# A change to a kernel

A Trainium2 kernel in raw Bass. Each change is traced through the code before it is run; then its result is given, and at the end why.

## The inputs

From the reference program:

~~~python
kernel_name = 'mk_lm_tower_d2_tok_ids512_r4_09aa1a'
~~~

The reference program's inputs, by name, type and shape:

~~~text
x: int32 [4, 512]
L0_tok_glove_tab: float32 [25000, 75]
L0_tok_fast_tab: float32 [25000, 75]
L0_tok_levy_tab: float32 [25000, 75]
L0_tok_W_glove: float32 [128, 75]
L0_tok_b_glove: float32 [128]
L0_tok_W_fast: float32 [128, 75]
L0_tok_b_fast: float32 [128]
L0_tok_W_levy: float32 [128, 75]
L0_tok_b_levy: float32 [128]
L0_tok_gW1_glove: float32 [10, 75]
L0_tok_gb1_glove: float32 [10]
L0_tok_gW2_glove: float32 [1, 10]
L0_tok_gb2_glove: float32 [1]
L0_tok_gW1_fast: float32 [10, 75]
L0_tok_gb1_fast: float32 [10]
L0_tok_gW2_fast: float32 [1, 10]
L0_tok_gb2_fast: float32 [1]
L0_tok_gW1_levy: float32 [10, 75]
L0_tok_gb1_levy: float32 [10]
L0_tok_gW2_levy: float32 [1, 10]
L0_tok_gb2_levy: float32 [1]
L0_attn_qkv_w: float32 [128, 384]
L0_attn_qkv_b: float32 [384]
L0_attn_ln_g: float32 [128]
L0_attn_ln_b: float32 [128]
L0_attn_out_w: float32 [128, 128]
L0_attn_out_b: float32 [128]
L0_ffn_gfc1_w: float32 [128, 128]
L0_ffn_gfc1_b: float32 [128]
L0_ffn_gfc2_w: float32 [8, 128]
L0_ffn_gfc2_b: float32 [8]
L0_ffn_W1: float32 [512, 128]
L0_ffn_b1: float32 [512]
L0_ffn_W2: float32 [128, 512]
L0_ffn_b2: float32 [128]
L0_ffn_ln_g: float32 [128]
L0_ffn_ln_b: float32 [128]
L0_ffn_tv_W1: float32 [8, 512, 128]
L0_ffn_tv_b1: float32 [8, 512]
L0_ffn_tv_W2: float32 [8, 128, 512]
L0_ffn_tv_b2: float32 [8, 128]
L0_ffn_tv_ln_g: float32 [8, 128]
L0_ffn_tv_ln_b: float32 [8, 128]
L1_attn_gamma: float32 [128]
L1_attn_w_qkv: float32 [128, 1536]
L1_attn_b_qkv: float32 [1536]
L1_attn_w_a: float32 [128, 512]
L1_attn_b_a: float32 [512]
L1_attn_w_out: float32 [512, 128]
L1_attn_b_out: float32 [128]
L1_ffn_gate_w: float32 [128, 8]
L1_ffn_w1: float32 [8, 128, 512]
L1_ffn_b1: float32 [8, 512]
L1_ffn_w2: float32 [8, 512, 128]
L1_ffn_b2: float32 [8, 128]
L1_ffn_ln_g: float32 [128]
L1_ffn_ln_b: float32 [128]
~~~

## The kernel

This version passes the check below. Parts that the changes do not touch are left out, as marked.

~~~python
from contextlib import ExitStack
import concourse.bass as bass
from concourse import mybir
ALU = mybir.AluOpType
ACT = mybir.ActivationFunctionType
F32 = mybir.dt.float32
I32 = mybir.dt.int32
X = mybir.AxisListType.X
HALF_PI = 1.5707963267948966
LN_EXP, TANH_SIN, GELU = "natural_log_exp_and_others", "silu_and_others", "gelu_and_others"
P = 128
B, S, D = 4, 512, 128
T = S // P
# ... lines 14 to 17 left out
E, FF = 8, 512
FC = FF // P
J = P // E
HEADS1, HD1 = 8, 64
# ... lines 22 to 27 stand in the diff
FILL = (9, 9, 9, 8, 8)
FILL_W = 3 * XW
PHASES = ((2, 17), (B - 1, 22))
NT = tuple(n for b, n in PHASES)
# ... lines 32 to 43 left out
LN_INV_MAX = 18.420680743952367
STEPS = {
# ... lines 46 to 57 left out
    "C.pe": ["trc", "trs", "kv", "o0", "o1"],
    "C.act": ["qc", "qs"],
    "C.dve": ["kv0", "kv1", "km0", "km1", "den0", "den1", "z", "o0", "o1"],
# ... lines 61 to 82 left out
    "F.dvee": ["e%d" % p for p in range(PAIRS)],
    "F.dves": [x % p for p in range(PAIRS) for x in ("sum%d", "cut%d")],
    "F.dveq": [x % p for p in range(PAIRS) for x in ("q%d", "k%d")],
    "F.pool": ["hb"],
    "F.pe": ["tr"],
    "F.pea": ["a%d" % p for p in range(PAIRS)],
    "F.pev": ["v%d" % t for t in range(T)],
    "F.peq": [x % p for p in range(PAIRS) for x in ("q%d", "k%d")],
    "F.act": ["xT"],
    "F.acte": ["e%d" % p for p in range(PAIRS)],
# ... lines 93 to 101 stand in the diff
    "S.act2": ["s"],
    "G.dve": ["m0", "m1"],
    "G.dve2": ["h"],
    "I.dve": ["st%d" % t for t in range(T)] + ["mv%d" % t for t in range(T)] + ["ve", "vv"] + ["y%d" % t for t in range(T)]
    + ["s1", "s2"] + ["max", "sub", "den", "rden", "p"] + ["top%d" % t for t in range(T)]
    + ["at%d" % t for t in range(T)] + ["is0", "is1"],
# ... lines 108 to 112 left out
    "R.dve": ["m", "w", "xw"] + ["c%d" % t for t in range(T)] + ["rk", "at", "pk", "pr", "pi"],
# ... lines 114 to 119 left out
    "K.dve2": ["y"],
    "K.dve": ["w1"],
    "K.pe": ["up"],
    "K.pe2": ["down"],
# ... lines 124 to 127 left out
    "J.dve2": ["h0", "h1"],
# ... lines 129 to 186 left out
def lm_tower(nc, a, out):
    xs = nc.dram_tensor("dealt", (ROWS, XW), F32, kind="Internal").ap()
    yo = nc.dram_tensor("experts_out", (2 * B * S, D), F32, kind="Internal").ap()
    ctx = ExitStack()
    with ctx:
        def sb(name, shape, dt=F32):
            return ctx.enter_context(nc.sbuf_tensor(name, shape, dt))
# ... lines 194 to 198 left out
        def wait(eng, step, b):
            if b >= 0:
                eng.wait_ge(sem[step.rsplit(".", 1)[0]], count(step, b))
# ... lines 202 to 204 left out
        def did(ins, step, b):
            name = step.rsplit(".", 1)[0]
            emitted[name] = emitted.get(name, 0) + 1
            assert emitted[name] == count(step, b), (step, b, emitted[name])
            ins.then_inc(sem[name], 1)
        def carve(arena, size):
            used = [0]
            def take(shape):
                n = 1
                for k in shape[1:]:
                    n *= k
                view = arena[0:shape[0], used[0]:used[0] + n]
                used[0] += n
                assert used[0] <= size, used[0]
                if len(shape) == 3:
                    view = view.rearrange("p (a b) -> p a b", a=shape[1])
                elif len(shape) == 4:
                    view = view.rearrange("p (a b c) -> p a b c", a=shape[1], b=shape[2])
                return view
            take.used = used
            return take
# ... lines 226 to 228 left out
        def few(name, shape, dt=F32):
            view = place_few(shape)
            return view if dt == F32 else view.bitcast(dt)
# ... lines 232 to 237 left out
        take = carve(arena1, SIZE1)
        e_in = [take([P, T, TABLES * DIM]) for i in range(B)]
        e_sc = [take([P, T, ES]) for i in range(2)]
        e_pr = take([P, T, TABLES * DIM])
        eT1 = [take([P, S]) for i in range(2)]
        eT2 = [take([ES - P, S]) for i in range(2)]
        ht = sb("ht", [P, FC, S])
        w1m = sb("w1m", [P, FF])
        w2m = sb("w2m", [P, FF])
        wide = sb("wide", [P, D])
        junk = ht[:, 0, :]
# ... lines 249 to 255 stand in the diff
        hid = [ht[:, i, :] for i in range(DEEP)]
        rt = few("rt", [P, 4, T, E])
        goal = [few("goal%d" % i, [P, 2, T], I32) for i in range(B)]
        spot = few("spot", [P, T, E])
# ... lines 260 to 267 left out
        before = few("before", [P, B * T + 1, E])
# ... lines 269 to 277 left out
        la = sb("la", [P, PAIRS, S])
        take = carve(la[:].rearrange("p a b -> p (a b)"), PAIRS * S)
        gw1 = take([GATE_H, TABLES, DIM + 1])
        gw2 = take([GATE_H, TABLES])
        gw2b = take([GATE_H, TABLES, P])
        wtok1 = take([P, D])
        wtok2 = take([ES - P, D])
        lnr = take([E + 1, 2 * D])
        lnco = take([E + 1, P])
        gatev = take([P, TABLES, DIM + 1])
# ... lines 288 to 323 left out
        xT_f = sb("xT_f", [P, S])
        mean = xT_f[:, 0:P]
# ... lines 326 to 350 left out
        vv = sb("vv", [P, T, HEADS1 * HD1])
        lb = sb("lb", [P, PAIRS, S])
        kk, qq = la, lb
        yg = [x.rearrange("p (t k c) -> p t k c", k=2, t=T) for x in (
            qkv[:].rearrange("p t c -> p (t c)")[:, 0:2 * T * D], vv[:].rearrange("p t c -> p (t c)")[:, 0:2 * T * D],
# ... lines 356 to 362 stand in the diff
        rw1 = big[:, 0:E * FF].rearrange("p (e f) -> p e f", e=E)
        rw2 = big[:, E * FF:].rearrange("p (e f) -> p e f", e=E)
        ej, ejn = (x[:].rearrange("p t c -> p (t c)")[:, T * XW:T * XW + max(NT) * 2 * E].rearrange("p (n e) -> p n e", e=2 * E)
# ... lines 366 to 394 left out
        full = rank[:, 2 * P + E:2 * P + E + 2 * E + 1]
        number = rank[:, 2 * P + E + 2 * E + 1:]
        wq = sb("wq", [P, 4 * 512])
        cols = wq[:, 0:S]
        wo1 = sb("wo1", [P, PAIRS, D])
        bq1 = few("bq1", [P, 3, PAIRS])
        nba = few("nba", [P, PAIRS])
        bv1 = sb("bv1", [P, HEADS1 * HD1])
# ... lines 403 to 409 stand in the diff
        eb1 = few("eb1", [P, E, FC])
        eb2 = sb("eb2", [E, D])
        b2e = sb("b2e", [P, E * D])
        rix = few("rix", [P, T, E], mybir.dt.uint32)
        r1 = few("r1", [P, 4, T])
        one = few("one", [P, 1])
        eps = few("eps", [P, 1])
        bank = [ctx.enter_context(nc.psum_tensor("bank%d" % i, [P, S], F32)) for i in range(8)]
        READ = {"T.tr1": "T.act.eT1", "T.tr2": "T.act.eT2", "T.h": "T.acth.h", "T.xT": "T.act.xT",
                "C.trc": "C.act.qc", "C.trs": "C.act.qs", "C.kv": "C.dve.km1", "C.o0": "C.dve.o0",
# ... lines 420 to 426 stand in the diff
        READ.update({"F.a%d" % p: "F.acte.e%d" % p for p in range(PAIRS)})
        READ.update({"F.v%d" % t: "F.dvev.v%d" % t for t in range(T)})
        READ.update({"F.q%d" % p: "F.dveq.q%d" % p for p in range(PAIRS)})
        READ.update({"F.k%d" % p: "F.dveq.k%d" % p for p in range(PAIRS)})
        READ.update({"A.qkv%d" % t: "A.dve.qkv%d" % t for t in range(T)})
        GROUPS = {("T", 3): ["tr1", "tr2"], ("T", 5): ["xT"], ("T", 7): ["h"],
                  ("A", 2): ["qkv%d" % t for t in range(T)],
                  ("C", 0): ["trc", "trs", "kv"], ("C", 2): ["o0", "o1"], ("O", 2): ["tr"], ("O", 4): ["out"],
# ... lines 435 to 441 stand in the diff
            GROUPS["F", 7 + 8 * p] = ["a%d" % p]
            GROUPS["F", 13 + 8 * p] = ["q%d" % p, "k%d" % p]
        def turns(engine):
# ... lines 445 to 449 left out
        ring = [g for s, b, ph in turns("pe") for g in [(s + "." + x, b) for x in GROUPS.get((s, ph), [])]
                if g[0] != "G.tr" or b % T < T - 1]
        for i, (g, b) in enumerate(ring):
            place[g, b] = (bank[i % RING], ring[i - RING] if i >= RING else None)
        def room(pe, g, b):
            at, last = place[g, b]
            if last:
                wait(pe, READ[last[0]], state(last[1]) if last[0] == "G.tr" else last[1])
            else:
                pe.wait_ge(s_banks, 2)
                pe.wait_ge(s_made, 2)
            return at
        def of(g, b):
            return place[g, b][0]
# ... lines 464 to 489 left out
        s_xg = [ctx.enter_context(nc.semaphore("s_xg%d" % q)) for q in range(len(BATCHES))]
        s_yo = [ctx.enter_context(nc.semaphore("s_yo%d" % q)) for q in range(len(BATCHES))]
        s_ew = [ctx.enter_context(nc.semaphore("s_ew%d" % e)) for e in range(E)]
# ... lines 493 to 498 stand in the diff
            for section, b, ph in turns(engine):
                programs[section](b, ph)
        @block.sync
        def _(sp):
# ... lines 503 to 516 left out
            for dst, src in ((wq, a["wq"]), (wo1, a["wo1"]), (bq1, a["bq1"]), (bv1, row("bv1", HEADS1 * HD1)),
                             (bo1, row("bo1", D)), (gam, a["gam"]), (causal, a["causal"])):
                sp.dma_start(dst[:], src).then_inc(s_w2, 16)
            for dst, src in ((gate, a["gate"]), (lngb1, a["lngb1"]), (eb1, a["eb1"]), (eb2, a["eb2"]), (rank, a["rank"]), (ids, a["ids"]),
                             (b2e, a["eb2"].rearrange("e d -> (e d)").rearrange("(o n) -> o n", o=1).to_broadcast([P, E * D]))):
# ... lines 522 to 524 left out
            part = xs.rearrange("r c -> (r c)").rearrange("(p k j) -> p k j", p=P, j=FILL_W)
            for i, n in enumerate(FILL):
                k = sum(FILL[:i])
                sp.dma_start(part[:, k:k + n, :], ones.unsqueeze(1).to_broadcast([P, n, FILL_W])).then_inc(s_zero, 16)
            sp.dma_start(yo.rearrange("(b p x) d -> b p x d", b=B, p=P)[B - 1], zeros.unsqueeze(1).to_broadcast([P, 2 * T, D]))\
              .then_inc(s_zero, 16)
            def section_X(q, ph):
# ... lines 532 to 539 left out
                if FIRST[f] + j == LATE:
                    wait(sp, "F.pea.a%d" % (PAIRS - 1), B - 1)
                    wait(sp, "F.pev.v%d" % (T - 1), B - 1)
                    wait(sp, "F.peq.k%d" % (PAIRS - 1), B - 1)
                    sp.dma_start(cols, row("cols", S)).then_inc(s_cols, 16)
                for t in range(j, j + m):
                    at = sp.value_load(off[f][0:1, t:t + 1], min_val=0, max_val=E * CAP)
                    sp.dma_start(tiles(f, t, 1)[:, 0, :], xs[bass.ds(at, P), :]).then_inc(s_xg[q], 16)
            def section_M(b, ph):
                if b == 0:
# ... lines 550 to 553 left out
                    wait(sp, "G.pe3.out", B * T - 1)
# ... lines 555 to 560 left out
            def section_U(b, ph):
                if b < B - 1:
                    wait(sp, "Y.dve.h1", b)
                    part = slice(0, T)
                else:
                    wait(sp, "J.dve2.h%d" % ph, 0)
                    part = slice(ph * T // 2, (ph + 1) * T // 2)
                sp.dma_start(out[b * S:(b + 1) * S, :].rearrange("(t p) d -> p t d", p=P)[:, part],
                             h[:, b * T:(b + 1) * T, :][:, part]).then_inc(s_out, 16)
# ... lines 570 to 572 left out
        def _(pool):
            def gather(b):
                for t in range(T):
                    pool.indirect_dma_start(
                        e_in[b][:, t, :], None, a["tables"],
                        bass.IndirectOffsetOnAxis(ap=idx[:, b * T + t:b * T + t + 1], axis=0)).then_inc(s_gather[b], 16)
# ... lines 579 to 653 left out
            def section_I(b, ph):
                i = b % 2
                if ph == 1:
                    wait(pool, "I.dve.vv", b)
# ... lines 658 to 669 left out
            def section_W(n, ph):
                f, j = OF_TILE[n]
                wait(pool, "K.dve2.y", n)
                at = tiles(f, j, 1)[:, 0, :]
# ... lines 674 to 679 left out
        def _(pe):
# ... lines 681 to 729 left out
            def section_C(b, ph):
# ... lines 731 to 747 left out
                if ph == 2:
                    for n in range(2):
# ... lines 750 to 752 left out
                        for j in range(2):
                            t = 2 * n + j
                            at = p[:, j * (D + HEADS0):(j + 1) * (D + HEADS0)]
# ... lines 756 to 758 left out
            def section_O(b, ph):
                i = b % 2
                if ph == 2:
                    p = room(pe, "O.tr", b)
                    wait(pe, "C.dve.o1", b)
# ... lines 764 to 782 left out
            def section_H(b, ph):
# ... lines 784 to 794 left out
                if ph in (4, 6):
# ... lines 796 to 798 left out
                    for r in range(2):
                        for c in range(4):
                            last = pe.matmul(p[2 * J * c:2 * J * (c + 1), :], selg[i][:, r, :], w[:, 2 * c + r, :],
                                             start=(r == 0), stop=(r == 1), skip_group_check=True)
                    did(last, "H.pe." + name, b)
                if ph == 4:
                    p = room(pe, "H.b", b)
# ... lines 806 to 809 left out
            def section_E(b, ph):
                if ph < 2:
                    for c in (2 * ph, 2 * ph + 1):
                        p = room(pe, "E.up%d" % c, b)
                        wait(pe, "H.dve.b1", b)
                        did(pe.matmul(p[:], w1m[:, c * P:(c + 1) * P], xT_d[:], start=True, stop=True), "E.pe.up%d" % c, b)
                if ph == 3:
                    p = room(pe, "E.down", b)
                    wait(pe, "H.dve.w2", b)
                    for c in range(FC):
                        wait(pe, "E.act.ht%d" % c, b)
                        for t in range(T):
                            last = pe.matmul(p[:, t * P:(t + 1) * P], ht[:, c, t * P:(t + 1) * P],
                                             w2m[:, c * D:(c + 1) * D], start=(c == 0 and t == 0), stop=(c == FC - 1),
                                             skip_group_check=True)
                    did(last, "E.pe.down", b)
            def section_F(b, ph):
                i = b % 2
                if ph == 3:
                    p = room(pe, "F.tr", b)
# ... lines 830 to 833 left out
                if ph == 5:
                    if b == 0:
                        pe.wait_ge(s_w2, 16 * 7)
# ... lines 837 to 844 stand in the diff
                        if b == 0:
                            pe.wait_ge(s_w2, 16 * 7)
                        p = room(pe, "F.a%d" % j, b)
                        wait(pe, "F.act.xT", b)
                        did(pe.matmul(p[:], wq[:, 3 * 512 + j * P:3 * 512 + (j + 1) * P], xT_f[:], start=True, stop=True),
                            "F.pea.a%d" % j, b)
                    if (ph - 7) % 8 == 6:
                        for at, name in enumerate("qk"):
                            p = room(pe, "F.%s%d" % (name, j), b)
                            wait(pe, "F.act.xT", b)
                            did(pe.matmul(p[:], wq[:, at * 512 + j * P:at * 512 + (j + 1) * P], xT_f[:], start=True, stop=True),
                                "F.peq.%s%d" % (name, j), b)
            def section_G(n, ph):
# ... lines 858 to 873 stand in the diff
                    for j in range(PAIRS):
# ... lines 875 to 895 stand in the diff
                    wait(pe, "S.act.kt", state(n))
                    wait(pe, "S.act2.s", state(n) - 1)
                    for j in range(PAIRS):
                        last = pe.matmul(bank[7][:, j * P:(j + 1) * P], kt[state(n) % 2][:, j, :], vv[:, c, j * P:(j + 1) * P],
                                         start=(c == 0 and j == 0), stop=True, skip_group_check=True)
# ... lines 901 to 907 stand in the diff
            def section_I(b, ph):
                if ph == 3:
                    p = room(pe, "I.tr", b)
# ... lines 911 to 914 left out
                if ph == 5:
                    p = room(pe, "I.lg", b)
# ... lines 917 to 920 left out
            def section_R(b, ph):
                if ph == 1:
                    p = room(pe, "R.cnt", b)
# ... lines 924 to 927 left out
            def section_Q(q, ph):
                g, j0, m = BATCHES[q]
                if ph == 0:
                    p = room(pe, "Q.tr", q)
# ... lines 932 to 935 left out
            def section_K(n, ph):
                g, j = OF_TILE[n]
                if ph == 1:
                    p = room(pe, "K.up", n)
# ... lines 940 to 956 left out
            def section_J(i, ph):
# ... lines 958 to 962 left out
                wait(pe, "K.dve2.y", n)
                for t in range(T):
                    last = pe.matmul(bank[7][:, t * P:(t + 1) * P], onto[i % SPOTS][:, t * P:(t + 1) * P],
                                     tiles(g, j, 1)[:, 0, 0:D], start=(i == 0 and t == 0), stop=(n == TILES - 1),
                                     skip_group_check=True)
# ... lines 968 to 975 left out
        def _(act):
# ... lines 977 to 989 left out
            act.activation(wide[:], wo0[:], ACT.Copy, scale=lngb0[:, 0:1]).then_inc(s_raw, 1)
            act.wait_ge(s_fold, 1)
            act.activation(wqkv0[:], bank[5][:, 0:3 * D], ACT.Copy).then_inc(s_made, 1)
            act.wait_ge(s_fold, 2)
            act.activation(wo0[:], bank[4][:, 0:D], ACT.Copy).then_inc(s_made, 1)
# ... lines 995 to 1019 left out
            def section_B(b, ph):
                qk = qkv[:, :, 0:2 * D]
# ... lines 1022 to 1036 left out
                if ph == 4:
# ... lines 1038 to 1041 left out
                    wait(act, "C.pe.o1", b - 1)
# ... lines 1043 to 1093 left out
            def section_F(b, ph):
                if ph == 1:
                    inverse_root("F", b, ve_f[:], 0.0, low[:], rstd_f[:])
                if ph == 4:
                    if b == 0:
                        act.wait_ge(s_w2, 16 * 7)
                        act.activation(gam2[:], gam[:], ACT.Copy, scale=float(D) ** 0.5).then_inc(s_gam, 1)
                        act.activation(nba[:], bq1[:, 2, :], ACT.Copy, scale=-1.0).then_inc(s_gam, 1)
                        act.wait_ge(s_gam, 2)
                    wait(act, "F.pe.tr", b)
                    wait(act, "F.pev.v3", b - 1)
                    wait(act, "F.peq.k3", b - 1)
                    did(act.activation(xT_f[:], of("F.tr", b)[:], ACT.Copy, scale=gam2[:]), "F.act.xT", b)
                if ph >= 7:
                    j, step = (ph - 7) // 8, (ph - 7) % 8
                    if step == 1:
                        tables(LN_EXP)
                        wait(act, "F.pea.a%d" % j, b)
                        if b:
                            wait(act, "S.pe.tr", state((b - 1) * T + 2))
                            wait(act, "G.pe.qk1", (b - 1) * T + 3)
                        did(act.activation(la[:, j, :], of("F.a%d" % j, b)[:], ACT.Exp, scale=-1.0, bias=nba[:, j:j + 1]),
                            "F.acte.e%d" % j, b)
                    if step == 3:
                        tables(LN_EXP)
                        wait(act, "F.dvee.e%d" % j, b)
                        did(act.activation(la[:, j, :], la[:, j, :], ACT.Ln, bias=one[:]), "F.actl.l%d" % j, b)
                    if step == 5:
                        tables(LN_EXP)
                        wait(act, "F.dves.cut%d" % j, b)
                        did(act.activation(lb[:, j, :], lb[:, j, :], ACT.Exp, scale=-1.0), "F.actc.cum%d" % j, b)
                        did(act.activation(la[:, j, :], la[:, j, :], ACT.Exp), "F.actc.inv%d" % j, b)
            def section_G(n, ph):
                k, c = n % 2, n % T
                if ph == 3 and c < T - 1:
                    if n == 0:
                        wait(act, "T.peh.h", B - 1)
                    wait(act, "S.pe.tr", state(n))
                    wait(act, "S.pe2.kv", state(n) - 2)
                    did(act.activation(kt[state(n) % 2][:].rearrange("p a b -> p (a b)"), of("G.tr", n)[:], ACT.Copy),
                        "S.act.kt", state(n))
# ... lines 1135 to 1141 stand in the diff
                    did(act.activation(ss[k][:].rearrange("p a b -> p (a b)"), bank[7][:], ACT.Copy, scale=HD1 ** -0.5),
                        "S.act2.s", state(n))
            def section_I(b, ph):
                if ph == 4:
# ... lines 1146 to 1149 left out
                    did(act.activation(xT_i[:], of("I.tr", b)[:], ACT.Identity, bias=lngb1[:, 1:2], scale=lngb1[:, 0:1]),
# ... lines 1151 to 1161 left out
            def section_Q(q, ph):
                g, j0, m = BATCHES[q]
                if ph == 1:
                    wait(act, "Q.pe.tr", q)
                    did(act.activation(tiles(g, j0, m)[:, :, 0:D],
                                       of("Q.tr", q)[:, 0:m * P].rearrange("p (j d) -> p j d", j=m),
                                       ACT.Identity, bias=lngb1[:, 1:2], scale=lngb1[:, 0:1]), "Q.act.x", q)
            def section_K(n, ph):
                g, j = OF_TILE[n]
                if ph == 2:
# ... lines 1172 to 1175 left out
                    wait(act, "K.pe2.down", n - DEEP)
# ... lines 1177 to 1193 left out
        def _(dve):
            dve.wait_ge(s_wtok, 16 * 6)
            dve.tensor_copy(gw2b[:], gw2[:].unsqueeze(2).to_broadcast([GATE_H, TABLES, P])).then_inc(s_gw2b, 1)
# ... lines 1197 to 1219 left out
            dve.tensor_copy(gb[:], lngb0[:, 1:2].to_broadcast([P, P])).then_inc(s_raw, 1)
# ... lines 1221 to 1267 left out
            def section_B(b, ph):
                qk = qkv[:, :, 0:2 * D].rearrange("p t (g c) -> p t g c", c=HD0)
# ... lines 1270 to 1296 left out
            def section_C(b, ph):
                i = b % 2
                if ph == 1:
                    wait(dve, "C.pe.kv", b)
                    wait(dve, "C.pe.o1", b - 1)
# ... lines 1302 to 1308 left out
                if ph == 3:
                    part = [of("C.o%d" % n, b)[:, 0:2 * (D + HEADS0)].rearrange("p (t c) -> p t c", t=2) for n in range(2)]
# ... lines 1311 to 1323 left out
            def section_O(b, ph):
                i = b % 2
                if ph == 0:
                    wait(dve, "C.dve.o1", b)
# ... lines 1328 to 1367 left out
            def section_E(b, ph):
                hb = h[:, b * T:(b + 1) * T, :]
                if ph == 4:
# ... lines 1371 to 1376 left out
                    for t in range(T):
                        did(dve.scalar_tensor_tensor(res[:, t, :], res[:, t, :], mv_e[:, t, 0:1], lnw[:, 0, :],
                                                     ALU.subtract, ALU.mult), "E.dve.g%d" % t, b)
                if ph == 6:
                    wait(dve, "E.actr.rstd", b)
                    wait(dve, "D.pool.hb", b)
                    for t in range(T):
                        wait(dve, "E.dve.g%d" % t, b)
                        ht_ = h[:, b * T + t, :]
                        did(dve.scalar_tensor_tensor(ht_, res[:, t, :], rstd_e[:, t:t + 1], ht_, ALU.mult, ALU.add),
                            "E.dve.h%d" % t, b)
            def section_F(b, ph):
                i = b % 2
                hb = h[:, b * T:(b + 1) * T, :]
                if ph == 0:
                    wait(dve, "E.dve.h3", b)
                    statistics("F", b, hb, stat_f, mv_f)
                    did(dve.tensor_scalar(low[:], mv_f[:, :, 1], EPS, 1e-24, ALU.add, ALU.mult), "F.dve.lo", b)
                    wait(dve, "F.dve.lo", b)
                    did(dve.scalar_tensor_tensor(ve_f[:], mv_f[:, :, 1], float(D), low[:], ALU.mult, ALU.max),
# ... lines 1397 to 1400 left out
                if ph == 6:
                    if b == 0:
                        dve.wait_ge(s_w2, 16 * 7)
                    wait(dve, "G.pe2.av", (b - 1) * T + 3)
                    for t in range(T):
                        wait(dve, "F.pev.v%d" % t, b)
                        did(dve.tensor_tensor(vv[:, t, :], of("F.v%d" % t, b)[:], bv1[:], ALU.add), "F.dvev.v%d" % t, b)
                if ph >= 7:
                    j, step = (ph - 7) // 8, (ph - 7) % 8
                    if step == 2:
                        wait(dve, "F.acte.e%d" % j, b)
                        did(dve.tensor_scalar(la[:, j, :], la[:, j, :], 1e10, None, ALU.min), "F.dvee.e%d" % j, b)
                    if step == 4:
                        wait(dve, "G.pe2.av", (b - 1) * T + 3)
                        wait(dve, "F.actl.l%d" % j, b)
# ... lines 1416 to 1422 stand in the diff
                        did(dve.scalar_tensor_tensor(qq[:, j, :], of("F.q%d" % j, b)[:], bq1[:, 0, j:j + 1], lb[:, j, :],
# ... lines 1424 to 1431 stand in the diff
                        wait(dve, "T.peh.h", B - 1)
# ... lines 1433 to 1440 stand in the diff
                    did(dve.tensor_tensor(h[:, n, :], h[:, n, :], of("G.out", n)[:, 0:D], ALU.add), "G.dve2.h", n)
            def section_I(b, ph):
                i = b % 2
                hb = h[:, b * T:(b + 1) * T, :]
                if ph == 0:
                    wait(dve, "G.dve2.h", b * T + 3)
                    statistics("I", b, hb, stat_i, mv_i)
                    did(dve.tensor_scalar(ve_i[:, 0], mv_i[:, :, 1], EPS, None, ALU.add), "I.dve.ve", b)
                    did(dve.tensor_scalar(ve_i[:, 1], mv_i[:, :, 1], 1.0 + EPS, EPS * EPS, ALU.mult, ALU.add), "I.dve.vv", b)
# ... lines 1450 to 1454 left out
                if ph == 2:
                    wait(dve, "I.pool.rstd", b)
                    for t in range(T):
                        did(dve.tensor_scalar(xy[i][:, :, t, 0:D], hb[:, t, :].unsqueeze(1).to_broadcast([P, 2, D]), mv_i[:, t, 0:1], rstd_i[:, 1, t:t + 1],
                                              ALU.subtract, ALU.mult), "I.dve.y%d" % t, b)
                if ph == 3:
                    wait(dve, "I.actx.x3", b - 1)
                    did(dve.scalar_tensor_tensor(s1_i[:, 1], mv_i[:, :, 0], -1.0, rstd_i[:, 0], ALU.mult, ALU.mult), "I.dve.s1", b)
                    did(dve.tensor_scalar(s1_i[:, 0], rstd_i[:, 0], 1.0, None, ALU.add), "I.dve.s2", b)
                if ph == 6:
                    wait(dve, "I.pe.lg", b)
                    lgt = of("I.lg", b)[:, 0:T * E].rearrange("p (t e) -> p t e", t=T)
                    did(dve.tensor_reduce(r1[:, 0], lgt, X, ALU.max), "I.dve.max", b)
                    wait(dve, "I.dve.max", b)
                    did(dve.tensor_tensor(rt[:, 0], lgt, r1[:, 0].unsqueeze(2).to_broadcast([P, T, E]), ALU.subtract),
# ... lines 1470 to 1490 left out
            def section_R(b, ph):
# ... lines 1492 to 1500 left out
                if ph == 2:
# ... lines 1502 to 1506 left out
                    at = before[:, b * T:(b + 1) * T + 1, :]
# ... lines 1508 to 1516 left out
                    wait(dve, "R.dve.at", b)
# ... lines 1518 to 1607 left out
            def section_K(n, ph):
                g, j = OF_TILE[n]
                if ph == 0:
# ... lines 1611 to 1618 left out
                    if n < WAYS:
                        wait(dve, "C.pe.o1", B - 1)
                    did(dve.tensor_copy(w1s[n % WAYS][:], big[:, bass.ds(e * FF, FF)]), "K.dve.w1", n)
                if ph == 4:
                    wait(dve, "K.pe2.down", n)
# ... lines 1624 to 1640 left out
            def section_J(i, ph):
                if ph == 0:
                    n = LATE + i
                    g, j = OF_TILE[n]
                    if i == 0:
                        dve.wait_ge(s_cols, 16)
                        wait(dve, "G.pe2.av", B * T - 1)
                    dve.wait_ge(s_xg[BATCH_OF[n]], 16 * BATCHES[BATCH_OF[n]][2])
                    wait(dve, "J.pe.sum", i - SPOTS)
                    at = tiles(g, j, 1)[:, 0, :]
                    did(dve.tensor_scalar(onto[i % SPOTS], cols, at[:, D + 1:D + 2], at[:, D + 2:D + 3],
                                          ALU.is_equal, ALU.mult), "J.dve.place", i)
                if ph == 2:
# ... lines 1654 to 1656 left out
                    for k in range(2):
                        part = slice(k * S // 2, (k + 1) * S // 2)
# ... lines 1659 to 1663 left out
def lay(i):
    import numpy as np
    def col(x):
        return np.asarray(x).reshape(-1, P).T
    a = {}
    a["idx"] = np.asarray(i["x"]).reshape(B * T, P).T
    names = ("glove", "fast", "levy")
    a["tables"] = np.concatenate([np.asarray(i["L0_tok_%s_tab" % n]) for n in names], axis=1)
    a["gw1"] = np.stack([np.concatenate([i["L0_tok_gW1_" + n], np.asarray(i["L0_tok_gb1_" + n])[:, None]], axis=1)
                         for n in names], axis=1)
    a["gw2"] = np.stack([np.asarray(i["L0_tok_gW2_" + n])[0] for n in names], axis=1)
    a["gb2"] = np.concatenate([i["L0_tok_gb2_" + n] for n in names])
    a["wtok"] = np.concatenate([np.asarray(i["L0_tok_W_" + n]).T for n in names]
                               + [np.asarray(i["L0_tok_b_" + n])[None] for n in names])
# ... lines 1678 to 1681 left out
    a["lngb0"] = np.stack([i["L0_attn_ln_g"], i["L0_attn_ln_b"]], axis=1)
    f = {k[7:]: np.asarray(v) for k, v in i.items() if k.startswith("L0_ffn_")}
    a["g1t"] = f["gfc1_w"].T
    a["g2r"] = np.repeat(f["gfc2_w"].T, J, axis=1)
    a["gcol"] = np.stack([f["gfc1_b"], np.repeat(f["gfc2_b"], J)], axis=1)
    a["w1t"] = f["W1"].T
    a["w2t"] = f["W2"].T.reshape(FC, P, D).transpose(1, 0, 2).reshape(P, FC * D)
    a["tv1"] = f["tv_W1"].transpose(0, 2, 1).reshape(E, D // J, J, FF).transpose(0, 2, 1, 3).reshape(P, D // J, FF)
    a["tv2"] = f["tv_W2"].transpose(0, 2, 1).reshape(E, FC, P // J, J, D).transpose(0, 3, 2, 1, 4).reshape(P, P // J, FC * D)
# ... lines 1691 to 1694 left out
    sel = np.zeros((P, 2, 2 * J), np.float32)
    for p in range(P):
        for r in range(2):
            sel[p, r, J * r + p % J] = 1
    a["sel"] = sel
    a["lnr"] = np.concatenate([np.concatenate([f["tv_ln_g"], f["tv_ln_b"]], axis=1),
                               np.concatenate([f["ln_g"], f["ln_b"]])[None]])
# ... lines 1702 to 1713 stand in the diff
    a["eb1"] = m["b1"].reshape(E, FC, P).transpose(2, 0, 1)
    a["eb2"] = m["b2"]
    a["rank"] = np.concatenate([np.triu(np.ones((P, P), np.float32), 1), np.ones((P, P), np.float32)]
                               + [np.tile(np.arange(n, dtype=np.float32) * k, (P, 1))
                                  for n, k in ((E, 1), (2 * E + 1, P), (max(NT), 1))], axis=1).astype(np.float32)
    a["ids"] = np.arange(2 * B * S, dtype=np.int32).reshape(B, P, T, 2).transpose(1, 0, 3, 2)
    a["cols"] = np.arange(2, 2 + S, dtype=np.float32)
    spots = np.broadcast_to(a["cols"].reshape(T, P).T[:, None, None, :], (P, B, 2, T))
    a["ids"] = np.stack([a["ids"], np.ascontiguousarray(spots).view(np.int32)], axis=4)
    a["ew1"] = m["w1"].transpose(1, 0, 2)
    a["ew2"] = m["w2"].reshape(E, FC, P, D).transpose(2, 0, 1, 3).reshape(P, E, FC * D)
    return {k: np.ascontiguousarray(v) for k, v in a.items()}
def kernel(**inputs):
    import numpy as np
# ... lines 1728 to 1736 left out
    return np.asarray(got.results[0]["out"]).reshape(B, S, D)
~~~

## The check

Each version is built for the chip and then run in the instruction-level simulator with its race detector on. The run must end, and the outputs must be finite and agree with the reference within bounds. A version can fail by a data race, a semaphore race, a deadlock, NaN or inf, wrong values, a read of memory that it has not written, or a refusal by the build. The simulator fills memory that was never written with NaN and refuses most reads of bytes that still belong to an earlier tile. The race detector takes semaphore waits and drains, with what follows from them, as order. Queue order serves between TensorE's matmuls and transposes, except in the row-tile case below; on another engine it does not order a compute instruction's write after an earlier compute instruction's read, whatever the distance. It also counts as data races, when nothing orders them, two engines on one PSUM bank and 32-partition quadrant, reads included; two matmuls from different row tiles of one tiling mode into one bank and quadrant; and two Pool instructions in which different Q7 cores both read or both write the same 16 partitions, the cores being counted from each operand's start partition. A wait on an engine's compute instruction covers its earlier compute instructions. Most reads of SBUF or PSUM bytes last written under another tensor's name are refused, padding included.

## Change 1, to the kernel above

~~~diff
--- before.py
+++ after.py
@@ -22,6 +22,8 @@
 PAIRS = HEADS1 * HD1 // P
 EPS = 1e-5
 LN_MERGE = 0.03
+HALF = P // 2
+SIMW = P + HALF
 CAP = B * S
 ROWS = E * CAP + P
 XW = D + 3
@@ -93,9 +95,9 @@
     "F.actl": ["l%d" % p for p in range(PAIRS)],
     "F.actc": [x % p for p in range(PAIRS) for x in ("cum%d", "inv%d")],
     "G.pe": ["qk0", "qk1"],
-    "G.pe2": ["av"],
+    "G.pe2": ["low", "old", "av"],
     "G.pe3": ["out"],
-    "G.act": ["o"],
+    "G.act": ["o0", "o1"],
     "S.pe": ["tr"],
     "S.pe2": ["kv"],
     "S.act": ["kt"],
@@ -249,7 +251,8 @@
         gb = sb("gb", [P, P])
         take = carve(arena1, SIZE1)
         kt = [take([P, PAIRS, P]) for i in range(2)]
-        sim = [take([P, 2, PAIRS, P]) for i in range(2)]
+        spare = [take([P, 2 * S]) for i in range(2)]
+        sim = [x[:, 0:2 * 2 * SIMW].rearrange("p (m g c) -> p m g c", m=2, g=2) for x in spare]
         oc = [take([P, PAIRS, P]) for i in range(2)]
         ss = [take([P, PAIRS, P]) for i in range(2)]
         xg0 = take([P, OWN, XW])
@@ -356,7 +359,7 @@
             vv[:].rearrange("p t c -> p (t c)")[:, 2 * T * D:], la[:].rearrange("p a b -> p (a b)")[:, 0:2 * T * D])]
         ones = w1s[0][:, 0:FILL_W]
         zeros = w1s[1][:, 0:D]
-        onto = [x[:].rearrange("p a b c -> p (a b c)")[:, i * S:(i + 1) * S] for x in sim for i in range(2)]
+        onto = [x[:, i * S:(i + 1) * S] for x in spare for i in range(2)]
         big = sb("big", [P, 2 * E * FF])
         tv1 = big[:, 0:E * FF].rearrange("p (i f) -> p i f", i=E)
         tv2 = big[:, E * FF:].rearrange("p (i f) -> p i f", i=E)
@@ -403,7 +406,7 @@
         bo1 = sb("bo1", [P, D])
         gam = few("gam", [P, 1])
         gam2 = few("gam2", [P, 1])
-        causal = sb("causal", [P, P])
+        causal = few("causal", [P, SIMW])
         low = few("low", [P, T])
         gate = few("gate", [P, E])
         lngb1 = few("lngb1", [P, 2])
@@ -420,7 +423,7 @@
                 "C.o1": "C.dve.o1", "O.tr": "O.act.oT", "O.out": "O.dve.h3",
                 "D.tr": "D.act.xT", "H.gh": "H.act.gh", "H.g": "H.dve.g", "H.w1": "H.dve.w1", "H.w2": "H.dve.w2",
                 "H.b": "H.dve.b2", "E.down": "E.dve.res", "F.tr": "F.act.xT", "G.tr": "S.act.kt",
-                "G.qk0": "G.dve.m0", "G.qk1": "G.dve.m1", "G.av": "G.act.o", "G.out": "G.dve2.h",
+                "G.qk0": "G.dve.m0", "G.qk1": "G.dve.m1", "G.av0": "G.act.o0", "G.av1": "G.act.o1", "G.out": "G.dve2.h",
                 "I.tr": "I.act.xT", "I.lg": "I.dve.sub", "R.cnt": "R.dve.rk", "Q.tr": "Q.act.x",
                 "K.up": "K.dve2.y"}
         READ.update({"E.up%d" % c: "E.act.ht%d" % c for c in range(FC)})
@@ -435,7 +438,7 @@
                   ("D", 3): ["tr"], ("H", 0): ["gh"], ("H", 2): ["g"], ("H", 4): ["w1", "b"], ("H", 6): ["w2"],
                   ("E", 0): ["up0", "up1"], ("E", 1): ["up2", "up3"], ("E", 3): ["down"],
                   ("F", 3): ["tr"], ("F", 5): ["v%d" % t for t in range(T)],
-                  ("G", 0): ["qk0", "qk1"], ("G", 2): ["tr"], ("G", 4): ["av"], ("G", 8): ["out"],
+                  ("G", 0): ["qk0", "qk1"], ("G", 2): ["tr"], ("G", 4): ["av0", "av1"], ("G", 8): ["out"],
                   ("I", 3): ["tr"], ("I", 5): ["lg"],
                   ("R", 1): ["cnt"], ("Q", 0): ["tr"], ("K", 1): ["up"]}
         for p in range(PAIRS):
@@ -493,6 +496,10 @@
         s_yg = [ctx.enter_context(nc.semaphore("s_yg%d" % b)) for b in range(B + 1)]
         s_out = ctx.enter_context(nc.semaphore("s_out"))
         block = ctx.enter_context(nc.Block())
+        side = [slice(0, HALF), slice(HALF, P)]
+        def halves(tokens, j):
+            view = tokens.rearrange("p (c h t) -> p c h t", c=T, h=2)
+            return view[:, :, ::-1] if j % 2 else view
         def row(name, n):
             return a[name].rearrange("(o n) -> o n", o=1).to_broadcast([P, n])
         def each(engine, programs):
@@ -837,8 +844,13 @@
                     for t in range(T):
                         p = room(pe, "F.v%d" % t, b)
                         wait(pe, "F.act.xT", b)
-                        did(pe.matmul(p[:], xT_f[:, t * P:(t + 1) * P], wq[:, 2 * 512:3 * 512], start=True, stop=True),
-                            "F.pev.v%d" % t, b)
+                        for k in range(2):
+                            for half in range(2):
+                                last = pe.matmul(p[side[half ^ k], :].rearrange("p (g k c) -> p k g c", g=2, k=2)[:, k],
+                                                 xT_f[:, t * P + half * HALF:t * P + (half + 1) * HALF],
+                                                 wq[:, 2 * 512:3 * 512].rearrange("p (g k c) -> p k g c", g=2, k=2)[:, k],
+                                                 start=True, stop=True)
+                        did(last, "F.pev.v%d" % t, b)
                 if ph >= 7:
                     j = (ph - 7) // 8
                     if (ph - 7) % 8 == 0:
@@ -858,16 +870,22 @@
                 b, c = n // T, n % T
                 k = n % 2
                 tk = slice(c * P, (c + 1) * P)
+                low, high = slice(c * P, c * P + HALF), slice(c * P + HALF, (c + 1) * P)
                 if ph == 0:
                     half = [room(pe, "G.qk%d" % m, n) for m in range(2)]
-                    for j in range(PAIRS):
-                        wait(pe, "F.dveq.k%d" % j, b)
-                        for m in range(2):
-                            rows = slice(m * HD1, (m + 1) * HD1)
-                            last = pe.matmul(half[m][:, j * P:(j + 1) * P], kk[rows, j, tk], qq[rows, j, tk],
-                                             start=True, stop=True)
-                            if j == PAIRS - 1:
-                                did(last, "G.pe.qk%d" % m, n)
+                    for g in range(2):
+                        at = g * SIMW
+                        for j in (2 * g, 2 * g + 1):
+                            wait(pe, "F.dveq.k%d" % j, b)
+                            for m in range(2):
+                                pe.matmul(half[m][side[j % 2], at:at + P], kk[side[m], j, (low, high)[j % 2]], qq[side[m], j, tk],
+                                          start=True, stop=True)
+                        for j in (2 * g, 2 * g + 1):
+                            for m in range(2):
+                                last = pe.matmul(half[m][side[1 - j % 2], at + P:at + SIMW], kk[side[m], j, (high, low)[j % 2]],
+                                                 qq[side[m], j, high], start=True, stop=True)
+                                if j == PAIRS - 1:
+                                    did(last, "G.pe.qk%d" % m, n)
                 if ph == 2 and c < T - 1:
                     p = room(pe, "G.tr", n)
                     wait(pe, "F.dveq.k3", b)
@@ -875,21 +893,51 @@
                         last = pe.transpose(p[:, j * P:(j + 1) * P], kk[:, j, tk], ident[:])
                     did(last, "S.pe.tr", state(n))
                 if ph == 4:
-                    p = room(pe, "G.av", n)
+                    part = [room(pe, "G.av%d" % i, n) for i in range(2)]
+                    def new_low(j, m):
+                        g, r = j // 2, j % 2
+                        return pe.matmul(part[r][side[m ^ r], g * P:(g + 1) * P],
+                                         vv[side[r], c, (2 * j + m) * HD1:(2 * j + m + 1) * HD1], sim[k][side[r], m, g, 0:P],
+                                         start=(g == 0), stop=False, skip_group_check=True)
+                    def new_high(j, m):
+                        g, r = j // 2, j % 2
+                        return pe.matmul(part[r][side[m ^ r], g * P + HALF:(g + 1) * P],
+                                         vv[side[1 - r], c, (2 * j + m) * HD1:(2 * j + m + 1) * HD1],
+                                         sim[k][side[1 - r], m, g, P:SIMW], start=False, stop=True, skip_group_check=True)
+                    def old(j, m):
+                        g, r = j // 2, j % 2
+                        return pe.matmul(part[r][side[m ^ r], g * P:(g + 1) * P],
+                                         ss[(n - 1) % 2][side[m], j, side[m]], qq[side[m], j, tk],
+                                         start=False, stop=False, skip_group_check=True)
                     wait(pe, "F.dvev.v3", b)
                     wait(pe, "G.dve.m1", n)
-                    for j in range(PAIRS):
-                        for m in range(2):
-                            last = pe.matmul(p[m * HD1:(m + 1) * HD1, j * P:(j + 1) * P],
-                                             vv[:, c, (2 * j + m) * HD1:(2 * j + m + 1) * HD1], sim[k][:, m, j, :],
-                                             start=(j == 0), stop=(c == 0), skip_group_check=True)
+                    for g in range(2):
+                        new_low(2 * g, 1)
+                        last = new_low(2 * g + 1, 0)
+                        if g == 1:
+                            did(last, "G.pe2.low", n)
+                        new_low(2 * g, 0)
+                        new_low(2 * g + 1, 1)
                     if c:
                         wait(pe, "S.act2.s", state(n - 1))
-                        for j in range(PAIRS):
-                            for m in range(2):
-                                rows = slice(m * HD1, (m + 1) * HD1)
-                                last = pe.matmul(p[rows, j * P:(j + 1) * P], ss[(n - 1) % 2][rows, j, rows],
-                                                 qq[rows, j, tk], start=False, stop=True, skip_group_check=True)
+                        for g in range(2):
+                            old(2 * g, 0)
+                            last = old(2 * g + 1, 1)
+                        did(last, "G.pe2.old", n)
+                    wait(pe, "G.pe2.low", n)
+                    for g in range(2 if c else 0):
+                        old(2 * g + 1, 0)
+                        old(2 * g, 1)
+                    for g in range(2):
+                        new_high(2 * g, 1)
+                        last = new_high(2 * g + 1, 0)
+                    if c == 0:
+                        did(last, "G.pe2.old", n)
+                    else:
+                        wait(pe, "G.pe2.old", n)
+                    for g in range(2):
+                        new_high(2 * g, 0)
+                        last = new_high(2 * g + 1, 1)
                     did(last, "G.pe2.av", n)
                 if ph == 5 and c < T - 1:
                     wait(pe, "F.dvev.v3", b)
@@ -901,7 +949,7 @@
                     did(last, "S.pe2.kv", state(n))
                 if ph == 8:
                     p = room(pe, "G.out", n)
-                    wait(pe, "G.act.o", n)
+                    wait(pe, "G.act.o1", n)
                     for j in range(PAIRS):
                         last = pe.matmul(p[:, 0:D], oc[k][:, j, :], wo1[:, j, :], start=(j == 0), stop=(j == PAIRS - 1))
                     did(last, "G.pe3.out", n)
@@ -1135,7 +1183,10 @@
                 if ph == 6:
                     wait(act, "G.pe2.av", n)
                     wait(act, "G.pe3.out", n - 2)
-                    did(act.activation(oc[k][:].rearrange("p a b -> p (a b)"), of("G.av", n)[:], ACT.Copy), "G.act.o", n)
+                    for i in range(2):
+                        did(act.activation(oc[k].rearrange("p (g i) c -> p i g c", i=2)[:, i],
+                                           of("G.av%d" % i, n)[:, 0:2 * P].rearrange("p (g c) -> p g c", g=2), ACT.Copy),
+                            "G.act.o%d" % i, n)
                 if ph == 7 and c < T - 1:
                     wait(act, "S.pe2.kv", state(n))
                     wait(act, "G.pe2.av", n - 1)
@@ -1416,7 +1467,8 @@
                         did(dve.tensor_tensor_scan(lb[:, j, :], la[:, j, :], la[:, j, :], 0.0, ALU.add, ALU.bypass),
                             "F.dves.sum%d" % j, b)
                         wait(dve, "F.dves.sum%d" % j, b)
-                        did(dve.tensor_scalar(la[:, j, :], lb[:, j, :], LN_INV_MAX, None, ALU.min), "F.dves.cut%d" % j, b)
+                        did(dve.tensor_scalar(halves(la[:, j, :], j), halves(lb[:, j, :], 0), LN_INV_MAX, None, ALU.min),
+                            "F.dves.cut%d" % j, b)
                     if step == 7:
                         wait(dve, "F.actc.cum%d" % j, b)
                         wait(dve, "F.peq.q%d" % j, b)
@@ -1424,8 +1476,9 @@
                                                      ALU.add, ALU.mult), "F.dveq.q%d" % j, b)
                         wait(dve, "F.actc.inv%d" % j, b)
                         wait(dve, "F.peq.k%d" % j, b)
-                        did(dve.scalar_tensor_tensor(kk[:, j, :], of("F.k%d" % j, b)[:], bq1[:, 1, j:j + 1], la[:, j, :],
-                                                     ALU.add, ALU.mult), "F.dveq.k%d" % j, b)
+                        did(dve.scalar_tensor_tensor(halves(kk[:, j, :], 0), halves(of("F.k%d" % j, b)[:], j),
+                                                     bq1[:, 1, j:j + 1], halves(la[:, j, :], 0), ALU.add, ALU.mult),
+                            "F.dveq.k%d" % j, b)
             def section_G(n, ph):
                 if ph == 1:
                     if n == 0:
@@ -1433,8 +1486,9 @@
                     wait(dve, "G.pe2.av", n - 2)
                     for m in range(2):
                         wait(dve, "G.pe.qk%d" % m, n)
-                        did(dve.tensor_tensor(sim[n % 2][:, m], of("G.qk%d" % m, n)[:].rearrange("p (a b) -> p a b", a=PAIRS),
-                                              causal[:].unsqueeze(1).to_broadcast([P, PAIRS, P]), ALU.mult), "G.dve.m%d" % m, n)
+                        did(dve.tensor_tensor(sim[n % 2][:, m],
+                                              of("G.qk%d" % m, n)[:, 0:2 * SIMW].rearrange("p (g c) -> p g c", g=2),
+                                              causal[:].unsqueeze(1).to_broadcast([P, 2, SIMW]), ALU.mult), "G.dve.m%d" % m, n)
                 if ph == 9:
                     wait(dve, "G.pe3.out", n)
                     wait(dve, "F.pool.hb", n // T)
@@ -1702,12 +1756,15 @@
     g = {k[8:]: np.asarray(v) for k, v in i.items() if k.startswith("L1_attn_")}
     inner = HEADS1 * HD1
     a["wq"] = np.concatenate([g["w_qkv"], g["w_a"]], axis=1)
-    a["wo1"] = g["w_out"].reshape(PAIRS, P, D).transpose(1, 0, 2)
+    wo1 = g["w_out"].reshape(PAIRS, P, D).transpose(1, 0, 2).copy()
+    wo1[:, 1::2] = np.roll(wo1[:, 1::2], HALF, axis=0)
+    a["wo1"] = wo1
     a["bq1"] = np.stack([col(g["b_qkv"][0:inner]), col(g["b_qkv"][inner:2 * inner]), col(g["b_a"])], axis=1)
     a["bv1"] = g["b_qkv"][2 * inner:]
     a["bo1"] = g["b_out"]
     a["gam"] = g["gamma"].reshape(P, 1)
-    a["causal"] = np.triu(np.full((P, P), HD1 ** -0.5, np.float32))
+    low = np.triu(np.full((HALF, P), HD1 ** -0.5, np.float32))
+    a["causal"] = np.tile(np.concatenate([low, low[:, 0:HALF]], axis=1), (2, 1))
     m = {k[7:]: np.asarray(v) for k, v in i.items() if k.startswith("L1_ffn_")}
     a["gate"] = m["gate_w"]
     a["lngb1"] = np.stack([m["ln_g"], m["ln_b"]], axis=1)
~~~

### Trace

1. Hunks in order.
- New constants HALF=64 and SIMW=192.
- G.pe2 gains steps low and old; G.act splits into o0 and o1.
- sim becomes a 768-column view of a 1024-column spare; onto now uses spare.
- causal moves to the few arena as [128,192].
- READ and GROUPS replace av by av0 and av1, one more PSUM ring bank per G.
- side and halves are added.
- F.v is written by four matmuls per token tile.
- QK uses 64-row by 64-column tiles.
- AV is rebuilt over two banks with internal waits.
- Act copies two banks into oc.
- DVE permutes la and kk halves for odd j, and masks 384 columns.
- lay rolls wo1 for odd j and rebuilds causal.

2. Space. Old sim was 2*4*128 = 1024 floats, and spare is 2*512 = 1024, so arena1 is unchanged. onto takes 0:512 and 512:1024 of each. causal takes 192 floats (768 bytes) of the few arena, whose size line is left out; no sum can be formed.

3. Is the half swap consistent? For odd j, cut writes `halves(la[:, j, :], j)` from unswapped lb, so la position low holds high tokens. inv keeps this. k is read from PSUM as `halves(of(...), j)` and multiplied by la unswapped, so kk for odd j has low and high tokens exchanged, and qq does not. The operands have three free dimensions beside the partition, with equal shapes [128,4,2,64]. In the k instruction la and kk are the same bytes under the same order, so the in-place write is elementwise.

4. vv. For k=1, half=0 (low tokens) goes to side[1], in columns of j=1 and 3. Each write has K=128, so only column tiles differ. Repeated start=True clears bits in the bank but not data, and nothing accumulates. All 128 partitions and 512 columns are written: 2 sides × 2 k × 256 columns. kt is a transpose of the swapped kk, and vv is swapped the same way for odd j, so S.pe2.kv sums the same pairs.

5. QK. Bank half[m] is written only with rows side[m], so each bank sees one row tile. j=0 writes low keys to side 0, columns 0:128, and high keys to side 1, columns 128:192. j=1 writes low keys (position high) to side 1, columns 0:128, and high keys to side 0, columns 128:192. g=1 does the same at 192. All 384 columns on both sides are filled before DVE reads 0:384. The did calls come at j=3 for m=0 and then m=1, each after every matmul of its bank. The mask is triu(64,128) beside triu(64,64), tiled over both sides, which is the causal rule for low and high keys.

6. AV indices. new_low for r=1 takes vv[side[1]], which holds low tokens for odd j, against sim side 1, columns 0:128, which holds low keys. new_high takes side[1-r], with columns 128:192, into output columns g*128+64 on. Both match. Head m lands in part[r] at side[m^r]; wo1 for odd j is rolled by 64, which matches. Bits: the first new_low of each side has start=True at g=0; g=1 finds its bits clear and overwrites; the old and high matmuls then accumulate. The numbers hold if the writes land in order.

7. Row tiles per bank and side:
- part0 side0 (m=0): low row 0, old row 0, high row 1.
- part0 side1 (m=1): low row 0, old row 1, high row 1.
- part1 side1 (m=0): low row 1, old row 0, high row 0.
- part1 side0 (m=1): low row 1, old row 1, high row 0.
Every change of row tile within one bank and side here needs a wait or an explicit drain. The Trainium skill's PSUM page says two TensorE writes from different row tiles into one bank and quadrant collide and that software has to keep them apart.

8. Middle trip, c=1. Low order is (0,1), (1,0), (0,0), (1,1), (2,1), (3,0) with did low, then (2,0), (3,1). Next old(0,0), old(1,1), old(2,0), old(3,1) with did old; these keep the row tile of their side. Then wait low: it covers (0,1), (1,0), (2,1), (3,0), exactly the lows under part0 side1 and part1 side1. old(1,0), old(0,1), old(3,0), old(2,1) and new_high(0,1), (1,0), (2,1), (3,0) write there. Then `wait(pe, "G.pe2.old", n)` covers low (2,0), (3,1) and the first olds. The last new_highs on part0 side0 and part1 side0 follow it. All is ordered. The last chunk, c=3, is the same.

9. First trip, c=0, n=0. The old loops are skipped (`range(2 if c else 0)`). After wait low, low (2,0) and (3,1) may still be in flight, since both were issued after the did. Then new_high(0,1), (1,0), (2,1), (3,0) are issued. What guards the final stage? `if c == 0: did(last, "G.pe2.old", n)` increments only; `wait(pe, "G.pe2.old", n)` is in the else branch. So new_high(0,0) and new_high(2,0) are issued with no wait that covers low (2,0).

10. Do these touch? new_low(2,0) is row tile 0, part0 side0, columns 128:256, and new_high(0,0) is row tile 1, part0 side0, columns 64:128: same bank and quadrants. new_high(2,0) writes columns 192:256, the same bytes as well. new_low(3,1), row tile 1, and new_high(1,1) and (3,1), row tile 0, meet the same way in part1 side0. Could another matmul bridge it? new_high(1,0) is row 0 and follows low (2,0) in queue order, but nothing then carries row 0 to row 1. Queue order does not serve across row tiles, so these pairs are unordered at n=0, 4, 8 and 12.

11. Semaphore counts: low, old, av are emitted in that order for both c=0 and c>0, matching the STEPS list, so the assert in did holds. Act waits G.pe2.av before reading both banks, and G.out waits o1, which covers o0. J.dve.place waits for the last av before spare is overwritten.

12. The ring gains one bank per G, and READ has entries for av0 and av1. RING and the turns order are left out, so a deadlock can be neither shown nor excluded.

13. Weighing: layouts, masks and weights are consistent. The missing wait at c=0 lets two row tiles write one bank and quadrant with nothing ordering them, first met at n=0. Few-arena space and ring order stay unseen and rank below it. The forecast is a data race in PSUM.

Verdict before the run: it fails with a data race (chance of passing: 5 in 100).

### Result

The version was refused by the build.

~~~text
AssertionError: scalar_tensor_tensor: in0 lowers to [[512, 128], [128, 4], [-64, 2], [1, 64]], which has 3 free dimensions of more than one element; the compiler back end takes at most two besides the partition dimension (contiguous dimensions merge: slice or rearrange the operand so that they do, or issue one scalar_tensor_tensor per outer index) (the compiler back end: "ScalarTensorTensor instruction requires 2D or 3D inputs")
  line 1244, in lm_tower: @block.vector
  line 1714, in _: each("dve", {"J": section_J, "T": section_T, "A": section_A, "B": section_B, "C": section_C, "O": section_O,
  line 507, in each: programs[section](b, ph)
  line 1479, in section_F: did(dve.scalar_tensor_tensor(halves(kk[:, j, :], 0), halves(of("F.k%d" % j, b)[:], j),
~~~

## Trying a fix

The message names `in0` of `scalar_tensor_tensor`, `halves(of("F.k%d" % j, b)[:], j)`. For odd `j`, `view[:, :, ::-1]` gives `[128, 4]`, `[-64, 2]`, `[1, 64]` after the partition pair `[512, 128]`. The step -64 prevents merging, so three free dimensions remain where two are allowed; for even `j` they merge. The change's `F.dveq.k` line set this off. A repair must keep the swap with at most two free dimensions: one instruction per token chunk leaves `[-64, 2]`, `[1, 64]` and disjoint columns. The count must rise once, on the last chunk. The `cut` instruction is a `tensor_scalar` and was emitted before this refusal. Separately, the refusal hides the missing wait that steps 9 and 10 found at `c == 0`; the patch also makes that wait unconditional.

~~~diff
--- before.py
+++ after.py
@@ -934,6 +934,5 @@
                     if c == 0:
                         did(last, "G.pe2.old", n)
-                    else:
-                        wait(pe, "G.pe2.old", n)
+                    wait(pe, "G.pe2.old", n)
                     for g in range(2):
                         new_high(2 * g, 0)
@@ -1477,7 +1476,8 @@
                         wait(dve, "F.actc.inv%d" % j, b)
                         wait(dve, "F.peq.k%d" % j, b)
-                        did(dve.scalar_tensor_tensor(halves(kk[:, j, :], 0), halves(of("F.k%d" % j, b)[:], j),
-                                                     bq1[:, 1, j:j + 1], halves(la[:, j, :], 0), ALU.add, ALU.mult),
-                            "F.dveq.k%d" % j, b)
+                        for t in range(T):
+                            last = dve.scalar_tensor_tensor(halves(kk[:, j, :], 0)[:, t], halves(of("F.k%d" % j, b)[:], j)[:, t],
+                                                            bq1[:, 1, j:j + 1], halves(la[:, j, :], 0)[:, t], ALU.add, ALU.mult)
+                        did(last, "F.dveq.k%d" % j, b)
             def section_G(n, ph):
                 if ph == 1:
~~~

Each chunk's operands have two free dimensions at most, and the four in-place writes touch disjoint columns. One increment on the fourth chunk keeps the count, and a wait on it covers the other three. At `c == 0` the wait on `old` follows its own increment in the queue, so it cannot block for good, and it orders the last row-tile change. The ring order with two `av` banks remains unseen and is the main risk; a pass is likely. Chance of passing: 82 in 100.

The patched version passed the check.

The pass confirms that the `k` instruction split per chunk is accepted and keeps the values; the patched version was not run on a chip. The split cures the refusal and keeps the swap. The added wait follows the row-tile rule, but no run tested it alone. At `c == 0` the last highs now also wait for highs just issued. Even `j`, whose operands merge, is split too.

## Why change 1 failed

The deciding rule comes from the build's message: free dimensions of more than one element are counted after contiguous ones merge, for an input of a `scalar_tensor_tensor`. No equal-shape argument replaces that count. Before the change the k instruction took plain slices of `kk`, `la` and the PSUM bank, each one contiguous run for every `j`, so the limit was never approached.

On a chip. The build refuses this version, so no program exists and nothing reaches a chip.

The trace in hindsight. Step 3 went wrong. It wrote "The operands have three free dimensions beside the partition, with equal shapes [128,4,2,64]" and went on to aliasing, as if equal shapes made legal operands. The count itself was not taken after merging: `halves(kk[:, j, :], 0)` and `halves(la[:, j, :], 0)` each merge into one run, and in the k instruction only `in0` at odd `j` keeps three. The strides follow from the printed `halves`, so what merges could be worked out. The limit itself is stated by the message. The Trainium skill's page on DVE scalar operands names an instruction layout of three 3-D patterns, `s3s3d3_tt`, which was a reason to count dimensions for each instruction.

Steps 9 and 10 found a second fault by the PSUM page's row-tile rule, and their reasoning holds in the code: at c=0 nothing orders low (2,0) before high (0,0). The patched version waits there. No run shows that race by itself, since the first version was refused and the patched version mends both. Step 13 forecast the race, although a build refusal comes before any simulation.

To carry over. When a change permutes a `scalar_tensor_tensor` operand by a rearranged or reversed view, write out its step and count pairs, merge the contiguous ones, and count those left, besides the partition dimension, that have more than one element: this build refuses more than two free dimensions.
